# A change to a kernel

A Trainium2 kernel in raw Bass. Each change is traced through the code before it is run; then its result is given, and at the end why.

## The inputs

From the reference program:

~~~python
kernel_name = 'mk_seq_postln_d1_jaxref_r8_bf76f9'
_drawn_inputs = setup_inputs
def setup_inputs(seed: int=0):
    np.random.seed(seed)
    _w = jnp.asarray
    def _L0_attn_setup():
        import jax, jax.numpy as jnp
        import numpy as np
        DIM = 128
        HEADS = 16
        HEAD_DIM = DIM // HEADS
        FEAT = 32
        B, N = (4, 512)
        def _elu1(x):
            return jnp.where(x > 0, x + 1.0, jnp.exp(x))
        key = jax.random.key(seed)
        k_x, k_qkv, k_proj, k_wo, k_bo = jax.random.split(key, 5)
        x = jax.random.normal(k_x, (B, N, DIM), dtype=jnp.float32)
        w_qkv = jax.random.normal(k_qkv, (DIM, 3 * DIM), dtype=jnp.float32) * (1.0 / np.sqrt(DIM))
        proj_matrix = jax.random.normal(k_proj, (HEADS, HEAD_DIM, FEAT), dtype=jnp.float32) * (1.0 / np.sqrt(HEAD_DIM))
        w_out = jax.random.normal(k_wo, (DIM, DIM), dtype=jnp.float32) * (1.0 / np.sqrt(DIM))
        b_out = jax.random.normal(k_bo, (DIM,), dtype=jnp.float32) * 0.01
        return {'x': x, 'w_qkv': w_qkv, 'proj_matrix': proj_matrix, 'w_out': w_out, 'b_out': b_out}
    _L0_attn_in = _L0_attn_setup()
    def _L0_ffn_setup():
        import jax, jax.numpy as jnp
        import numpy as np
        EPS = 1e-12
        def _l2norm(v):
            n = jnp.sqrt(jnp.sum(v * v, axis=-1, keepdims=True))
            return v / jnp.maximum(n, EPS)
        key = jax.random.key(seed)
        ks = jax.random.split(key, 6)
        B, S, D, F, E = (2, 256, 128, 512, 8)
        std = 0.02
        return {'x': jax.random.normal(ks[0], (B, S, D), jnp.float32), 'Wp': jax.random.normal(ks[1], (D, D), jnp.float32) * (1.0 / np.sqrt(D)), 'sim_matrix': jax.random.normal(ks[2], (E, D), jnp.float32) * std, 'temperature': jnp.asarray(1.0, jnp.float32), 'W1': jax.random.normal(ks[3], (E, D, F), jnp.float32) * (1.0 / np.sqrt(D)), 'b1': jnp.zeros((E, F), jnp.float32), 'W2': jax.random.normal(ks[4], (E, F, D), jnp.float32) * (1.0 / np.sqrt(F)), 'b2': jnp.zeros((E, D), jnp.float32)}
    _L0_ffn_in = _L0_ffn_setup()
    _d = {'L0_attn_x': _L0_attn_in['x'], 'L0_attn_w_qkv': _L0_attn_in['w_qkv'], 'L0_attn_proj_matrix': _L0_attn_in['proj_matrix'], 'L0_attn_w_out': _L0_attn_in['w_out'], 'L0_attn_b_out': _L0_attn_in['b_out'], 'L0_ffn_Wp': _L0_ffn_in['Wp'], 'L0_ffn_sim_matrix': _L0_ffn_in['sim_matrix'], 'L0_ffn_temperature': _L0_ffn_in['temperature'], 'L0_ffn_W1': _L0_ffn_in['W1'], 'L0_ffn_b1': _L0_ffn_in['b1'], 'L0_ffn_W2': _L0_ffn_in['W2'], 'L0_ffn_b2': _L0_ffn_in['b2']}
    _x0 = _d['L0_attn_x']
    _d['L0_attn_x'] = jax.random.normal(jax.random.fold_in(jax.random.key(seed), 1), (8, 512, 128), dtype=_x0.dtype)
    del _x0
    return _d
def setup_inputs(seed=0):
    import zlib
    import numpy as np
    out = dict(_drawn_inputs(seed))
    spreads = {'L0_ffn_b1': (0.0, 0.1), 'L0_ffn_b2': (0.0, 0.1)}
    factors = {}
    for name, (base, spread) in spreads.items():
        noise = np.random.default_rng([zlib.crc32(name.encode()), seed]).standard_normal(out[name].shape)
        drawn = base * np.exp(spread * noise) if base else spread * noise
        out[name] = jnp.asarray(drawn.astype(out[name].dtype))
    for name, factor in factors.items():
        out[name] = (out[name] * factor).astype(out[name].dtype)
    return out
~~~

## The kernel

This version passes the check below. Parts that the changes do not touch are left out, as marked.

~~~python
from contextlib import ExitStack
import concourse.bass as bass
from concourse import mybir
F32 = mybir.dt.float32
F32R = mybir.dt.float32r
U32 = mybir.dt.uint32
ALU = mybir.AluOpType
ACT = mybir.ActivationFunctionType
AX = mybir.AxisListType
def build_layer(nc, x, w_qkv, proj_matrix, w_out, b_out, wp, sim, temperature, w1, b1, w2, b2, out, comb_dram):
    SEQS, N, D = x.shape
    HEADS, HD, FEAT = proj_matrix.shape
    E, _, F = w1.shape
    P = 128
    T = N // P
    NF = HEADS * FEAT
    FC = NF // P
    HC = HEADS // FC
    VW = HD + 1
    KC = HC * VW
    CH = F // P
    SLOTS = E * CH
    UNITS = SLOTS // 2
    RING = 4
    UPB = 2
    TOP = 8
    LN_EPS, DEN_EPS, NORM_EPS = 1e-5, 1e-8, 1e-12
    HEAD = 3
    LAG = 6
    HI_ON_DVE = (3, 7, 11, 15)
    assert D == P and N == 512 and NF == 512 and UNITS % RING == 0
    with ExitStack() as ctx:
        def sb(name, shape, dt=F32):
            return ctx.enter_context(nc.sbuf_tensor(name, shape, dt))
        def sem(name):
            return ctx.enter_context(nc.semaphore(name))
        ident = sb("ident", [P, P])
# ... lines 38 to 57 left out
        GW = D + E
# ... lines 59 to 63 left out
        x_tok = sb("x_tok", [P, T, D])
        xb = sb("xb", [P, T, D])
        xT_hi, xT_lo = sb("xT_hi", [P, N], F32R), sb("xT_lo", [P, N], F32R)
        v_ext = sb("v_ext", [P, T, HEADS, VW])
        expo = sb("expo", [P, 2, 2 * NF])
        k_feat = sb("k_feat", [P, T, NF])
# ... lines 70 to 74 left out
        attnT = sb("attnT", [P, N])
# ... lines 76 to 81 left out
        scores = sb("scores", [P, T, E])
# ... lines 83 to 88 left out
        comb = sb("comb", [P, T, E])
        combT = sb("combT", [E, N])
        comb_wide = sb("comb_wide", [P, E, N])
        x2T_hi, x2T_lo = sb("x2T_hi", [P, N], F32R), sb("x2T_lo", [P, N], F32R)
# ... lines 93 to 102 left out
        up_ps = [ctx.enter_context(nc.psum_tensor(f"up_ps{i}", [P, N], F32)) for i in range(UPB)]
        down_ps = [ctx.enter_context(nc.psum_tensor(f"down_ps{i}", [P, N], F32)) for i in range(2)]
        pair = [ctx.enter_context(nc.psum_tensor(f"att_ps{i}", [P, 2, N], F32)) for i in range(2)]
        A = [pair[0][:, 0, :], pair[0][:, 1, :], pair[1][:, 0, :], pair[1][:, 1, :]]
# ... lines 107 to 118 left out
        s_xT, s_xT_hi, s_xT_lo = sem("s_xT"), sem("s_xT_hi"), sem("s_xT_lo")
        s_v, s_v_ext = sem("s_v"), sem("s_v_ext")
        s_pre = sem("s_pre")
        s_exp, s_cap, s_feat = sem("s_exp"), sem("s_cap"), sem("s_feat")
        s_kv, s_kv_bd = sem("s_kv"), sem("s_kv_bd")
# ... lines 124 to 128 left out
        s_x2T, s_x2T_hi, s_x2T_lo = sem("s_x2T"), sem("s_x2T_hi"), sem("s_x2T_lo")
        s_gate, s_sq = sem("s_gate"), sem("s_sq")
        s_nc, s_in_norm = sem("s_nc"), sem("s_in_norm")
        s_scores = sem("s_scores")
        s_best, s_gap, s_tanh = sem("s_best"), sem("s_gap"), sem("s_tanh")
        s_route, s_comb = sem("s_route"), sem("s_comb")
        s_combT, s_combT_sb, s_combT_out = sem("s_combT"), sem("s_combT_sb"), sem("s_combT_out")
        s_wide = [sem(f"s_wide{e}") for e in range(E)]
        s_up, s_gelu = sem("s_up"), sem("s_gelu")
# ... lines 138 to 140 left out
        s_added = sem("s_added")
# ... lines 142 to 144 left out
        HI_ACT, HI_DVE = UNITS - len(HI_ON_DVE), len(HI_ON_DVE)
# ... lines 146 to 148 left out
        def cols(t):
            return slice(t * P, (t + 1) * P)
        def half(i):
            return slice(i * N, (i + 1) * N)
        def wait_if(eng, semaphore, value):
            if isinstance(value, int) and value <= 0:
                return
            eng.wait_ge(semaphore, value)
        def wait_apart(eng, semaphore, value):
            if isinstance(value, int):
                wait_if(eng, semaphore, value)
                return
            value = eng.to_reg(value)
            eng.wait_ge(s_const, 12)
            eng.wait_ge(semaphore, value)
        block = ctx.enter_context(nc.Block())
        @block.sync
        def _(sp):
            def load_x(b):
                wait_apart(sp, s_xT, b)
                wait_apart(sp, s_xb, b)
                sp.dma_start(x_tok[:, :, :], x_view[b]).then_inc(s_x_in, 16)
# ... lines 171 to 179 left out
            def store(b):
                wait_apart(sp, s_y, b + 1)
                sp.dma_start(out_view[b], y_out[:, :, :]).then_inc(s_out, 16)
# ... lines 183 to 205 left out
            for b in (SEQS - 2, SEQS - 1):
                spread_comb(b)
                store(b)
            sp.wait_ge(s_out, 16 * SEQS)
        @block.gpsimd
        def _(pool):
            def bias_x(b):
                pool.wait_ge(s_x_in, 16 * b + 16)
                wait_if(pool, s_ln1, 4 * (b - 1) + 1)
                nc.gpsimd.tensor_tensor(xb[:, :, :], x_tok[:, :, :],
                                        bo[:, :].unsqueeze(1).broadcast_to([P, T, D]), ALU.add).then_inc(s_xb, 1)
            def root_ln1(b):
                pool.wait_ge(s_ln1, 4 * b + 4)
                nc.gpsimd.tensor_tensor(rs1[:, :], ve1[:, :], minus_half[:, :], ALU.pow).then_inc(s_rs1, 1)
            def root_norm(b):
                pool.wait_ge(s_nc, b + 1)
                nc.gpsimd.tensor_tensor(inv_norm[:, :], norm_c[:, :], minus_half[:, :], ALU.pow).then_inc(s_in_norm, 1)
            def root_ln2(b):
                pool.wait_ge(s_ln2, 3 * b + 3)
                nc.gpsimd.tensor_tensor(rs2[:, :], ve2[:, :], minus_half[:, :], ALU.pow).then_inc(s_rs2, 1)
            def start_y(b):
                pool.wait_ge(s_x2T_lo, b + 1)
                wait_if(pool, s_yT, b)
                nc.gpsimd.tensor_tensor(yT[:, :], x2T_hi[:, :].bitcast(F32), x2T_lo[:, :].bitcast(F32), ALU.add)\
                    .then_inc(s_added, 1)
            def add_expert(b, e):
                pool.wait_ge(s_scaled, E * b + e + 1)
                pool.wait_ge(s_added, (E + 1) * b + e + 1)
                nc.gpsimd.tensor_tensor(yT[:, :], yT[:, :], scaled[:, e % 2, :], ALU.add).then_inc(s_added, 1)
            nc.gpsimd.memset(ident[:, :], 0.0).then_inc(s_const, 1)
            nc.gpsimd.memset(head_mask[:, :], 1.0).then_inc(s_const, 1)
            nc.gpsimd.memset(kv_mask[:, :], 1.0).then_inc(s_const, 1)
# ... lines 238 to 246 left out
            nc.gpsimd.affine_select(out=kv_mask[:, :], in_=kv_mask[:, :], compare_op=ALU.is_ge, fill=0.0, base=0,
                                    pattern=[[-FEAT, HC]], channel_multiplier=1).then_inc(s_const, 1)
            pool.wait_ge(s_const, 9)
            nc.gpsimd.affine_select(out=head_mask[:, :], in_=head_mask[:, :], compare_op=ALU.is_ge, fill=0.0,
                                    base=HD - 1, pattern=[[HD, HEADS]], channel_multiplier=-1).then_inc(s_const, 1)
            nc.gpsimd.affine_select(out=kv_mask[:, :], in_=kv_mask[:, :], compare_op=ALU.is_ge, fill=0.0,
                                    base=FEAT - 1, pattern=[[FEAT, HC]], channel_multiplier=-1).then_inc(s_const, 1)
            nc.gpsimd.memset(v_ext[:, :, :, :], 1.0).then_inc(s_const, 1)
            pool.wait_ge(s_sim, 3)
            nc.gpsimd.tensor_tensor(sim_s[:, 2:3], sim_s[:, 1:2], minus_half[0:E, 0:1], ALU.pow).then_inc(s_sim_root, 1)
            pool.wait_ge(s_in_wo, 32)
            bias_x(0)
            root_ln1(0)
            root_norm(0)
            start_y(0)
            def step(b):
                bias_x(b + 1)
                for e in (0, 1, 2, 3, 4):
                    add_expert(b, e)
                root_ln1(b + 1)
                for e in (5, 6, 7):
                    add_expert(b, e)
                root_norm(b + 1)
                root_ln2(b)
                start_y(b + 1)
            step(0)
            with pool.Fori(1, SEQS - 1) as b:
                step(b)
            for e in range(E):
                add_expert(SEQS - 1, e)
            root_ln2(SEQS - 1)
        @block.tensor
        def _(pe):
            def three(dst, w_hi, w_lo, m_hi, m_lo, start=True, stop=True):
                nc.tensor.matmul(dst, w_hi, m_hi, start=start, stop=False)
                nc.tensor.matmul(dst, w_hi, m_lo, start=False, stop=False)
                return nc.tensor.matmul(dst, w_lo, m_hi, start=False, stop=stop)
            def transpose_x(b):
                pe.wait_ge(s_x_in, 16 * b + 16)
                wait_if(pe, s_scores, b)
                for t in range(T):
                    mm = nc.tensor.transpose(A[0][:, cols(t)], x_tok[:, t, :], ident[:, :])
                mm.then_inc(s_xT, 1)
            def values(b):
                pe.wait_ge(s_xT_lo, b + 1)
                wait_if(pe, s_combT_sb, b)
                for t in range(T):
                    mm = three(A[1][:, cols(t)], xT_hi[:, cols(t)], xT_lo[:, cols(t)], wv_hi[:, :], wv_lo[:, :])
                mm.then_inc(s_v, 1)
            def keys(b, i):
                if i == 0:
                    wait_if(pe, s_y, b - 1)
                else:
                    pe.wait_ge(s_v_ext, b + 1)
                for j in range(2):
                    t = cols(2 * i + j)
                    mm = three(pair[1 - i][:, j, :], xT_hi[:, t], xT_lo[:, t], wk_hi[:, :], wk_lo[:, :])
                mm.then_inc(s_pre, 1)
            def queries(b, i):
                pe.wait_ge(s_feat, 4 * b + i + 1)
                for j in range(2):
                    c = cols(2 * i + j)
                    mm = three(pair[1 - i][:, j, :], wq_hi[:, c], wq_lo[:, c], xT_hi[:, :], xT_lo[:, :])
                mm.then_inc(s_pre, 1)
            def sum_keys_values(b):
                pe.wait_ge(s_feat, 4 * b + 3)
                for c in range(FC):
                    for t in range(T):
                        mm = nc.tensor.matmul(A[2][:, c * KC:(c + 1) * KC], k_feat[:, t, cols(c)],
                                              v_ext[:, t, c * HC:(c + 1) * HC, :], start=(t == 0), stop=(t == T - 1))
                mm.then_inc(s_kv, 1)
            def numerators(b):
                pe.wait_ge(s_feat, 4 * b + 4)
                pe.wait_ge(s_kv_bd, b + 1)
                for t in range(T):
                    for c in range(FC):
                        at = (t % 2 * FC + c) * KC
                        mm = nc.tensor.matmul(A[3 if t < 2 else 0][:, at:at + KC], q_feat[:, c, cols(t)],
                                              kv_bd[:, c, :, :], start=True, stop=True)
                mm.then_inc(s_num, 1)
            def transpose_attn(b):
                pe.wait_ge(s_attn, b + 1)
                for t in range(T):
                    mm = nc.tensor.transpose(A[2][:, cols(t)], attn[:, t, :, :].rearrange("p h i -> p (h i)"), ident[:, :])
                mm.then_inc(s_aT, 1)
            def mix_heads(b):
                pe.wait_ge(s_attnT, b + 1)
                for t in range(T):
                    mm = nc.tensor.matmul(A[1][:, cols(t)], attnT[:, cols(t)], wo[:, :], start=True, stop=True)
                mm.then_inc(s_mix, 1)
            def transpose_x2(b):
                pe.wait_ge(s_x2, b + 1)
                for t in range(T):
                    mm = nc.tensor.transpose(A[2][:, cols(t)], x2[:, t, :], ident[:, :])
                mm.then_inc(s_x2T, 1)
            def gate(b):
                pe.wait_ge(s_x2T_lo, b + 1)
                for t in range(T):
                    at = t % 2 * GW
                    mm = three(A[3 if t < 2 else 0][:, at:at + GW], x2T_hi[:, cols(t)], x2T_lo[:, cols(t)],
                               gate_hi[:, :], gate_lo[:, :])
                mm.then_inc(s_gate, 1)
            def transpose_comb(b):
                pe.wait_ge(s_comb, b + 1)
                for t in range(T):
                    mm = nc.tensor.matmul(A[1][0:E, cols(t)], comb[:, t, :], ident[:, :], start=True, stop=True)
                mm.then_inc(s_combT, 1)
            def transpose_y(b):
                pe.wait_ge(s_added, (E + 1) * (b + 1))
                for t in range(T):
                    mm = nc.tensor.transpose(A[2][:, cols(t)], yT[:, cols(t)], ident[:, :])
                mm.then_inc(s_yT, 1)
            def up(b, s):
                wait_if(pe, s_gelu, b * SLOTS + s - UPB + 1)
                three(up_ps[s % UPB][:, :], w1_hi[:, cols(s)], w1_lo[:, cols(s)],
                      x2T_hi[:, :], x2T_lo[:, :]).then_inc(s_up, 1)
            def down(b, s):
                e, c, u = s // CH, s % CH, s // 2
                if s % 2 == 0:
                    pe.wait_ge(s_lo, b * UNITS + u + 1)
                if c == 0:
                    wait_if(pe, s_scaled, b * E + e - 1)
                mm = three(down_ps[e % 2][:, :], w2_hi[:, cols(s)], w2_lo[:, cols(s)],
                           h_hi[:, u % RING, half(s % 2)], h_lo[:, u % RING, half(s % 2)],
                           start=(c == 0), stop=(c == CH - 1))
                if s % 2 == 1:
                    mm.then_inc(s_used, 1)
            def slot(b, s):
                up(b, s)
                if s >= LAG:
                    down(b, s - LAG)
            pe.wait_ge(s_const, 12)
            pe.wait_ge(s_in_qkv, 32)
            for i in range(2):
                mm = nc.tensor.transpose(up_ps[1][:, cols(i)], wqkv_raw[:, cols(i)], ident[:, :])
            mm.then_inc(s_wqkT_ps, 1)
            transpose_x(0)
            pe.wait_ge(s_wqkT, 1)
            pe.wait_ge(s_proj_bd, 1)
            for i in range(2):
                mm = nc.tensor.matmul(down_ps[i][:, :], wqkT[:, i, :], y_out[:, :, :].rearrange("p t d -> p (t d)"),
                                      start=True, stop=True)
            mm.then_inc(s_fold, 1)
            pe.wait_ge(s_in_gate, 48)
            pe.wait_ge(s_in_bias, 32)
# ... lines 392 to 395 left out
            nc.tensor.matmul(up_ps[0][:, P + 2 * E:P + 2 * E + SLOTS], b1_rows[:, :], ident[0:SLOTS, 0:SLOTS],
                             start=True, stop=True).then_inc(s_cols_ps, 1)
            pe.wait_ge(s_fold_lo, 3)
            values(0)
            keys(0, 0)
            keys(0, 1)
            queries(0, 0)
            queries(0, 1)
            pe.wait_ge(s_cols, 3)
            nc.tensor.matmul(up_ps[1][:, 0:E], wp_raw[:, :], simT[:, :], start=True, stop=True).then_inc(s_gfold, 1)
            sum_keys_values(0)
            numerators(0)
            transpose_attn(0)
            pe.wait_ge(s_in_wo, 32)
            mix_heads(0)
            transpose_x2(0)
            pe.wait_ge(s_gw_lo, 2)
            gate(0)
            pe.wait_ge(s_w1_lo, 1)
            for s in range(HEAD):
                slot(0, s)
            pe.wait_ge(s_w2_lo, 1)
            def step(b):
                for s in range(HEAD, SLOTS):
                    if s == 4:
                        transpose_x(b + 1)
                    if s == 5:
                        transpose_comb(b)
                    if s == 6:
                        values(b + 1)
                        keys(b + 1, 0)
                    if s == 8:
                        keys(b + 1, 1)
                    if s == 13:
                        queries(b + 1, 0)
                    if s == 14:
                        queries(b + 1, 1)
                    if s == 18:
                        sum_keys_values(b + 1)
                    if s == 20:
                        numerators(b + 1)
                    if s == 22:
                        transpose_attn(b + 1)
                    if s == 24:
                        mix_heads(b + 1)
                    slot(b, s)
                transpose_x2(b + 1)
                for s in range(SLOTS - LAG, SLOTS):
                    down(b, s)
                gate(b + 1)
                for s in range(HEAD):
                    if s == 2:
                        transpose_y(b)
                    slot(b + 1, s)
            step(0)
            with pe.Fori(1, SEQS - 1) as b:
                step(b)
            for s in range(HEAD, SLOTS):
                if s == 5:
                    transpose_comb(SEQS - 1)
                slot(SEQS - 1, s)
            for s in range(SLOTS - LAG, SLOTS):
                down(SEQS - 1, s)
            transpose_y(SEQS - 1)
        @block.scalar
        def _(act):
            def x_high(b):
                act.wait_ge(s_xT, b + 1)
                wait_if(act, s_pre, 4 * b)
                nc.scalar.activation(xT_hi[:, :], A[0], ACT.Copy).then_inc(s_xT_hi, 1)
            def exps(b, i):
                act.wait_ge(s_pre, 4 * b + i + 1)
                wait_if(act, s_feat, 4 * b + i - 1)
                nc.scalar.activation(expo[:, i % 2, :], pair[1 - i % 2][:, :, :].rearrange("p j n -> p (j n)"),
                                     ACT.Exp).then_inc(s_exp, 1)
            def attention_T(b):
                act.wait_ge(s_aT, b + 1)
                wait_if(act, s_mix, b)
                nc.scalar.activation(attnT[:, :], A[2], ACT.Copy).then_inc(s_attnT, 1)
            def x2_high(b):
                act.wait_ge(s_x2T, b + 1)
                wait_if(act, s_up, SLOTS * b)
                wait_if(act, s_added, (E + 1) * (b - 1) + 1)
                nc.scalar.activation(x2T_hi[:, :], A[2], ACT.Copy).then_inc(s_x2T_hi, 1)
            def square_norms(b):
                act.wait_ge(s_gate, b + 1)
                for t in range(T):
                    at = t % 2 * GW
                    ins = nc.scalar.activation(squares[:, t, :], A[3 if t < 2 else 0][:, at:at + D], ACT.Square,
                                               accum_out=norm_sq[:, t:t + 1])
                ins.then_inc(s_sq, 1)
            def gap_to_tanh(b):
                act.wait_ge(s_gap, b + 1)
                nc.scalar.activation(gap_tanh[:, :], gap[:, :], ACT.Tanh, scale=0.5).then_inc(s_tanh, 1)
            def comb_T(b):
                act.wait_ge(s_combT, b + 1)
                wait_if(act, s_combT_out, 16 * b)
                nc.scalar.activation(combT[:, :], A[1][0:E, :], ACT.Copy).then_inc(s_combT_sb, 1)
            def gelu(b, s):
                u = s // 2
                act.wait_ge(s_up, b * SLOTS + s + 1)
                if s % 2 == 0:
                    wait_if(act, s_lo, b * UNITS + u - RING + 1)
                nc.scalar.activation(h[:, u % RING, half(s % 2)], up_ps[s % UPB][:, :], ACT.Gelu,
                                     bias=b1_col[:, s:s + 1]).then_inc(s_gelu, 1)
            def high(b, u):
                if u in HI_ON_DVE:
                    return
                act.wait_ge(s_gelu, b * SLOTS + 2 * u + 2)
                wait_if(act, s_used, b * UNITS + u - RING + 1)
                nc.scalar.activation(h_hi[:, u % RING, :], h[:, u % RING, :], ACT.Copy).then_inc(s_hi_act, 1)
            def slot(b, s):
                gelu(b, s)
                if s % 2 == 0 and s:
                    high(b, s // 2 - 1)
            act.wait_ge(s_wqkT_ps, 1)
            nc.scalar.activation(wqkT[:, :, :].rearrange("p i d -> p (i d)"), up_ps[1][:, 0:2 * P], ACT.Copy)\
                .then_inc(s_wqkT, 1)
            nc.scalar.activation(wv_hi[:, :], wqkv_raw[:, 2 * D:3 * D], ACT.Copy).then_inc(s_fold_hi, 1)
            x_high(0)
            act.wait_ge(s_fold, 1)
            nc.scalar.activation(wk_hi[:, :], down_ps[1][:, :], ACT.Copy).then_inc(s_fold_hi, 1)
            nc.scalar.activation(wq_hi[:, :], down_ps[0][:, :], ACT.Copy).then_inc(s_fold_hi, 1)
            act.wait_ge(s_cols_ps, 1)
            nc.scalar.activation(gate_hi[:, 0:D], up_ps[0][:, 0:D], ACT.Copy).then_inc(s_gw_hi, 1)
            nc.scalar.activation(simT[:, :], up_ps[0][:, P:P + E], ACT.Copy).then_inc(s_cols, 1)
            nc.scalar.activation(b2_col[:, :], up_ps[0][:, P + E:P + 2 * E], ACT.Copy).then_inc(s_cols, 1)
            nc.scalar.activation(b1_col[:, :], up_ps[0][:, P + 2 * E:P + 2 * E + SLOTS], ACT.Copy).then_inc(s_cols, 1)
            exps(0, 0)
            exps(0, 1)
            act.wait_ge(s_in_w1, 16)
            nc.scalar.activation(w1_hi[:, :], w1_raw, ACT.Copy).then_inc(s_w1_hi, 1)
            exps(0, 2)
            exps(0, 3)
            act.wait_ge(s_gfold, 1)
            nc.scalar.activation(gate_hi[:, D:GW], up_ps[1][:, 0:E], ACT.Copy).then_inc(s_gw_hi, 1)
            act.wait_ge(s_in_w2, 16)
            nc.scalar.activation(w2_hi[:, :], w2_raw, ACT.Copy).then_inc(s_w2_hi, 1)
            attention_T(0)
            x2_high(0)
            square_norms(0)
            act.wait_ge(s_w1_lo, 1)
            for s in range(HEAD):
                slot(0, s)
                if s == 2:
                    gap_to_tanh(0)
            def step(b):
                for s in range(HEAD, SLOTS):
                    slot(b, s)
                    if s == 4:
                        x_high(b + 1)
                    if s == 5:
                        comb_T(b)
                    if s == 8:
                        exps(b + 1, 0)
                        exps(b + 1, 1)
                    if s == 14:
                        exps(b + 1, 2)
                        exps(b + 1, 3)
                    if s == 22:
                        attention_T(b + 1)
                high(b, UNITS - 1)
                x2_high(b + 1)
                square_norms(b + 1)
                for s in range(HEAD):
                    slot(b + 1, s)
                gap_to_tanh(b + 1)
            step(0)
            with act.Fori(1, SEQS - 1) as b:
                step(b)
            for s in range(HEAD, SLOTS):
                slot(SEQS - 1, s)
                if s == 5:
                    comb_T(SEQS - 1)
            high(SEQS - 1, UNITS - 1)
        @block.vector
        def _(dve):
            def x_low(b):
                dve.wait_ge(s_xT_hi, b + 1)
                nc.vector.tensor_tensor(xT_lo[:, :], A[0], xT_hi[:, :].bitcast(F32), ALU.subtract).then_inc(s_xT_lo, 1)
            def take_values(b):
                dve.wait_ge(s_v, b + 1)
                wait_if(dve, s_kv, b)
                nc.vector.tensor_copy(v_ext[:, :, :, 0:HD].rearrange("p t h i -> p (t h) i"),
                                      A[1].rearrange("p (g i) -> p g i", i=HD)).then_inc(s_v_ext, 1)
            def features(b, i):
                dve.wait_ge(s_exp, 4 * b + i + 1)
                nc.vector.tensor_scalar(expo[:, i % 2, :], expo[:, i % 2, :], 1.0, None, ALU.min).then_inc(s_cap, 1)
                dve.wait_ge(s_cap, 4 * b + i + 1)
                if i < 2:
                    wait_if(dve, s_kv, b)
                    dst = k_feat[:, 2 * i:2 * i + 2, :]
                else:
                    wait_if(dve, s_num, b)
                    dst = q_feat[:, 2 * i - 4:2 * i - 2, :]
                nc.vector.scalar_tensor_tensor(
                    out=dst.rearrange("p j n -> p (j n)"), in0=pair[1 - i % 2][:, :, :].rearrange("p j n -> p (j n)"),
                    scalar=1.0, in1=expo[:, i % 2, :], op0=ALU.add, op1=ALU.max).then_inc(s_feat, 1)
            def mask_key_values(b):
                dve.wait_ge(s_kv, b + 1)
                wait_if(dve, s_num, b)
                nc.vector.tensor_tensor(kv_bd[:, :, :, :],
                                        A[2][:, 0:FC * KC].rearrange("p (c j i) -> p c j i", c=FC, j=HC),
                                        kv_mask[:, :].unsqueeze(1).unsqueeze(3).broadcast_to([P, FC, HC, VW]),
                                        ALU.mult).then_inc(s_kv_bd, 1)
            def normalize_heads(b):
                dve.wait_ge(s_num, b + 1)
                G = 2 * HEADS
                views = [A[3][:, 0:G * VW].rearrange("p (g i) -> p g i", i=VW),
                         A[0][:, 0:G * VW].rearrange("p (g i) -> p g i", i=VW)]
                flat = den[:, :, :].rearrange("p t h -> p (t h)")
                for i, v in enumerate(views):
                    nc.vector.tensor_scalar(flat[:, i * G:(i + 1) * G], v[:, :, HD], DEN_EPS, None, ALU.add)\
                        .then_inc(s_den, 1)
                dve.wait_ge(s_den, 3 * b + 2)
                nc.vector.reciprocal(inv_den[:, :, :].rearrange("p t h -> p (t h)"), flat).then_inc(s_den, 1)
                dve.wait_ge(s_den, 3 * b + 3)
                wait_if(dve, s_aT, b)
                for i, v in enumerate(views):
                    ins = nc.vector.tensor_tensor(
                        attn[:, 2 * i:2 * i + 2, :, :].rearrange("p t h i -> p (t h) i"), v[:, :, 0:HD],
                        inv_den[:, 2 * i:2 * i + 2, :].rearrange("p t h -> p (t h)").unsqueeze(2)
                        .broadcast_to([P, G, HD]), ALU.mult)
                ins.then_inc(s_attn, 1)
# ... lines 620 to 629 left out
            def sum_and_statistics(b):
                dve.wait_ge(s_mix, b + 1)
                dve.wait_ge(s_xb, b + 1)
                nc.vector.tensor_tensor(s1[:, :, :].rearrange("p t d -> p (t d)"), A[1],
                                        xb[:, :, :].rearrange("p t d -> p (t d)"), ALU.add).then_inc(s_ln1, 1)
                dve.wait_ge(s_ln1, 4 * b + 1)
                row_statistics(lambda t: s1[:, t, :], st1, mv1, ve1, s_ln1, 4 * b + 1)
            def norm_rows(b):
                dve.wait_ge(s_rs1, b + 1)
                wait_if(dve, s_x2T, b)
                for t in range(T):
                    ins = nc.vector.tensor_scalar(x2[:, t, :], s1[:, t, :], mv1[:, t, 0:1], rs1[:, t:t + 1],
                                                  ALU.subtract, ALU.mult)
                ins.then_inc(s_x2, 1)
            def x2_low(b):
                dve.wait_ge(s_x2T_hi, b + 1)
                nc.vector.tensor_tensor(x2T_lo[:, :], A[2], x2T_hi[:, :].bitcast(F32), ALU.subtract)\
                    .then_inc(s_x2T_lo, 1)
            def guard_norms(b):
                dve.wait_ge(s_sq, b + 1)
                nc.vector.tensor_scalar(norm_c[:, :], norm_sq[:, :], NORM_EPS ** 2, None, ALU.max).then_inc(s_nc, 1)
            def top_two(b):
                dve.wait_ge(s_in_norm, b + 1)
                for i in range(2):
                    ins = nc.vector.tensor_tensor(
                        scores[:, 2 * i:2 * i + 2, :],
                        A[3 if i == 0 else 0][:, 0:2 * GW].rearrange("p (t g) -> p t g", g=GW)[:, :, D:GW],
                        inv_norm[:, 2 * i:2 * i + 2].unsqueeze(2).broadcast_to([P, 2, E]), ALU.mult)
                ins.then_inc(s_scores, 1)
                wait_apart(dve, s_scores, b + 1)
                for t in range(T):
                    ins = nc.vector.max(best[:, t, :], scores[:, t, :])
                ins.then_inc(s_best, 1)
                dve.wait_ge(s_best, b + 1)
                nc.vector.tensor_tensor(gap[:, :], best[:, :, 0], best[:, :, 1], ALU.subtract).then_inc(s_gap, 1)
                for t in range(T):
                    ins = nc.vector.max_index(best_i[:, t, :], best[:, t, :], scores[:, t, :])
                ins.then_inc(s_route, 1)
                dve.wait_ge(s_route, 3 * b + 1)
                nc.vector.tensor_tensor(chosen[:, :, :, :], iota8[:, :, :, :],
                                        best_i[:, :, 0:2].unsqueeze(3).broadcast_to([P, T, 2, E]), ALU.is_equal)
            def combine(b):
                dve.wait_ge(s_tanh, b + 1)
                nc.vector.tensor_scalar(probs[:, :, 0], gap_tanh[:, :], 0.5, 0.5, ALU.mult, ALU.add)
                nc.vector.tensor_scalar(probs[:, :, 1], gap_tanh[:, :], -0.5, 0.5, ALU.mult, ALU.add)\
                    .then_inc(s_route, 1)
                dve.wait_ge(s_route, 3 * b + 2)
                nc.vector.tensor_tensor(weighted[:, :, :, :], chosen[:, :, :, :],
                                        probs[:, :, :].unsqueeze(3).broadcast_to([P, T, 2, E]), ALU.mult)\
                    .then_inc(s_route, 1)
                dve.wait_ge(s_route, 3 * b + 3)
                wait_if(dve, s_combT, b)
                nc.vector.tensor_tensor(comb[:, :, :], weighted[:, :, 0, :], weighted[:, :, 1, :], ALU.add)\
                    .then_inc(s_comb, 1)
            def low(b, u):
                wait_if(dve, s_used, b * UNITS + u - RING + 1)
                if u in HI_ON_DVE:
                    dve.wait_ge(s_gelu, b * SLOTS + 2 * u + 2)
                    nc.vector.tensor_copy(h_hi[:, u % RING, :], h[:, u % RING, :]).then_inc(s_hi_dve, 1)
                    dve.wait_ge(s_hi_dve, b * HI_DVE + hi_rank[u])
                else:
                    dve.wait_ge(s_hi_act, b * HI_ACT + hi_rank[u])
                nc.vector.tensor_tensor(h_lo[:, u % RING, :], h[:, u % RING, :], h_hi[:, u % RING, :].bitcast(F32),
                                        ALU.subtract).then_inc(s_lo, 1)
            def scale(b, e):
                dve.wait_ge(s_used, b * UNITS + 2 * e + 2)
                dve.wait_ge(s_wide[e], 16 * b + 16)
                wait_if(dve, s_added, (E + 1) * b + (e if e >= 2 else e - 1))
                nc.vector.scalar_tensor_tensor(out=scaled[:, e % 2, :], in0=down_ps[e % 2][:, :],
                                               scalar=b2_col[:, e:e + 1], in1=comb_wide[:, e, :],
                                               op0=ALU.add, op1=ALU.mult).then_inc(s_scaled, 1)
            def last_norm(b):
                dve.wait_ge(s_yT, b + 1)
                row_statistics(lambda t: A[2][:, cols(t)], st2, mv2, ve2, s_ln2, 3 * b)
            def last_rows(b):
                dve.wait_ge(s_rs2, b + 1)
                wait_if(dve, s_out, 16 * b)
                for t in range(T):
                    ins = nc.vector.tensor_scalar(y_out[:, t, :], A[2][:, cols(t)], mv2[:, t, 0:1], rs2[:, t:t + 1],
                                                  ALU.subtract, ALU.mult)
                ins.then_inc(s_y, 1)
            def slot(b, s):
                if s % 2 == 0 and s:
                    low(b, s // 2 - 1)
                if s >= 10 and s % 4 == 2:
                    scale(b, (s - 10) // 4)
# ... lines 716 to 733 left out
            for lo, whole, hi in ((wv_lo, wqkv_raw[:, 2 * D:3 * D], wv_hi), (wk_lo, down_ps[1][:, :], wk_hi),
                                  (wq_lo, down_ps[0][:, :], wq_hi)):
                nc.vector.tensor_tensor(lo[:, :], whole, hi[:, :].bitcast(F32), ALU.subtract).then_inc(s_fold_lo, 1)
            take_values(0)
            features(0, 0)
            features(0, 1)
            dve.wait_ge(s_gw_hi, 1)
            dve.wait_ge(s_cols, 3)
            nc.vector.tensor_tensor(gate_lo[:, 0:D], up_ps[0][:, 0:D], gate_hi[:, 0:D].bitcast(F32), ALU.subtract)\
                .then_inc(s_gw_lo, 1)
            features(0, 2)
            features(0, 3)
            dve.wait_ge(s_gw_hi, 2)
            nc.vector.tensor_tensor(gate_lo[:, D:GW], up_ps[1][:, 0:E], gate_hi[:, D:GW].bitcast(F32), ALU.subtract)\
                .then_inc(s_gw_lo, 1)
            mask_key_values(0)
            normalize_heads(0)
            dve.wait_ge(s_w1_hi, 1)
            nc.vector.tensor_tensor(w1_lo[:, :], w1_raw, w1_hi[:, :].bitcast(F32), ALU.subtract).then_inc(s_w1_lo, 1)
            sum_and_statistics(0)
            norm_rows(0)
            x2_low(0)
            dve.wait_ge(s_w2_hi, 1)
            nc.vector.tensor_tensor(w2_lo[:, :], w2_raw, w2_hi[:, :].bitcast(F32), ALU.subtract).then_inc(s_w2_lo, 1)
            guard_norms(0)
            top_two(0)
            for s in range(HEAD):
                slot(0, s)
            combine(0)
            def step(b):
                for s in range(HEAD, SLOTS):
                    slot(b, s)
                    if s == 4:
                        x_low(b + 1)
                    if s == 6:
                        take_values(b + 1)
                    if s == 9:
                        features(b + 1, 0)
                    if s == 10:
                        features(b + 1, 1)
                    if s == 15:
                        features(b + 1, 2)
                    if s == 16:
                        features(b + 1, 3)
                    if s == 18:
                        mask_key_values(b + 1)
                    if s == 20:
                        normalize_heads(b + 1)
                    if s == 24:
                        sum_and_statistics(b + 1)
                    if s == 26:
                        norm_rows(b + 1)
                low(b, UNITS - 1)
                x2_low(b + 1)
                scale(b, E - 2)
                scale(b, E - 1)
                guard_norms(b + 1)
                slot(b + 1, 0)
                slot(b + 1, 1)
                top_two(b + 1)
                slot(b + 1, 2)
                last_norm(b)
                combine(b + 1)
                last_rows(b)
            step(0)
            with dve.Fori(1, SEQS - 1) as b:
                step(b)
            for s in range(HEAD, SLOTS):
                slot(SEQS - 1, s)
            low(SEQS - 1, UNITS - 1)
            scale(SEQS - 1, E - 2)
            scale(SEQS - 1, E - 1)
            last_norm(SEQS - 1)
            last_rows(SEQS - 1)
_INS = ["L0_attn_x", "L0_attn_w_qkv", "L0_attn_proj_matrix", "L0_attn_w_out", "L0_attn_b_out", "L0_ffn_Wp",
        "L0_ffn_sim_matrix", "L0_ffn_temperature", "L0_ffn_W1", "L0_ffn_b1", "L0_ffn_W2", "L0_ffn_b2"]
def kernel(**inputs):
# ... lines 811 to 816 left out
    for name in _INS:
# ... lines 818 to 821 left out
        args.append(nc.dram_tensor(f"in_{name}_dram", a.shape, _mybir.dt.from_np(a.dtype), kind="ExternalInput").ap())
    shape = inputs["L0_attn_x"].shape
    out = nc.dram_tensor("out_0_dram", shape, _mybir.dt.float32, kind="ExternalOutput").ap()
    scratch = nc.dram_tensor("comb_scratch", (inputs["L0_ffn_sim_matrix"].shape[0], shape[1]), _mybir.dt.float32,
# ... lines 826 to 830 left out
~~~

## The check

Each version is built for the chip and then run in the instruction-level simulator with its race detector on. The run must end, and the outputs must be finite and agree with the reference within bounds. A version can fail by a data race, a semaphore race, a deadlock, NaN or inf, wrong values, a read of memory that it has not written, or a refusal by the build. The simulator fills memory that was never written with NaN and refuses most reads of bytes that still belong to an earlier tile.

## Change 1, to the kernel above

~~~diff
--- before.py
+++ after.py
@@ -27,6 +27,7 @@
     LN_EPS, DEN_EPS, NORM_EPS = 1e-5, 1e-8, 1e-12
     HEAD = 3
     LAG = 6
+    AT = dict(gate=1, scores=3, tanh=6, x=3, y=4, values=6, comb=8, keys=10, kv=14, queries=16, num=20, attnT=22, mix=24)
     HI_ON_DVE = (3, 7, 11, 15)
     assert D == P and N == 512 and NF == 512 and UNITS % RING == 0
     with ExitStack() as ctx:
@@ -258,8 +259,10 @@
             bias_x(0)
             root_ln1(0)
             root_norm(0)
-            start_y(0)
-            def step(b):
+            def step(b, first=False):
+                if not first:
+                    root_ln2(b - 1)
+                start_y(b)
                 bias_x(b + 1)
                 for e in (0, 1, 2, 3, 4):
                     add_expert(b, e)
@@ -267,11 +270,11 @@
                 for e in (5, 6, 7):
                     add_expert(b, e)
                 root_norm(b + 1)
-                root_ln2(b)
-                start_y(b + 1)
-            step(0)
+            step(0, first=True)
             with pool.Fori(1, SEQS - 1) as b:
                 step(b)
+            root_ln2(SEQS - 2)
+            start_y(SEQS - 1)
             for e in range(E):
                 add_expert(SEQS - 1, e)
             root_ln2(SEQS - 1)
@@ -283,36 +286,38 @@
                 return nc.tensor.matmul(dst, w_lo, m_hi, start=False, stop=stop)
             def transpose_x(b):
                 pe.wait_ge(s_x_in, 16 * b + 16)
-                wait_if(pe, s_scores, b)
-                for t in range(T):
-                    mm = nc.tensor.transpose(A[0][:, cols(t)], x_tok[:, t, :], ident[:, :])
+                for t in range(T):
+                    mm = nc.tensor.transpose(A[1][:, cols(t)], x_tok[:, t, :], ident[:, :])
                 mm.then_inc(s_xT, 1)
             def values(b):
                 pe.wait_ge(s_xT_lo, b + 1)
-                wait_if(pe, s_combT_sb, b)
                 for t in range(T):
                     mm = three(A[1][:, cols(t)], xT_hi[:, cols(t)], xT_lo[:, cols(t)], wv_hi[:, :], wv_lo[:, :])
                 mm.then_inc(s_v, 1)
             def keys(b, i):
                 if i == 0:
                     wait_if(pe, s_y, b - 1)
+                    wait_if(pe, s_scores, b)
                 else:
                     pe.wait_ge(s_v_ext, b + 1)
+                    wait_if(pe, s_combT_sb, b)
                 for j in range(2):
                     t = cols(2 * i + j)
                     mm = three(pair[1 - i][:, j, :], xT_hi[:, t], xT_lo[:, t], wk_hi[:, :], wk_lo[:, :])
                 mm.then_inc(s_pre, 1)
             def queries(b, i):
                 pe.wait_ge(s_feat, 4 * b + i + 1)
+                if i == 1:
+                    pe.wait_ge(s_kv_bd, b + 1)
                 for j in range(2):
                     c = cols(2 * i + j)
                     mm = three(pair[1 - i][:, j, :], wq_hi[:, c], wq_lo[:, c], xT_hi[:, :], xT_lo[:, :])
                 mm.then_inc(s_pre, 1)
             def sum_keys_values(b):
-                pe.wait_ge(s_feat, 4 * b + 3)
+                pe.wait_ge(s_feat, 4 * b + 2)
                 for c in range(FC):
                     for t in range(T):
-                        mm = nc.tensor.matmul(A[2][:, c * KC:(c + 1) * KC], k_feat[:, t, cols(c)],
+                        mm = nc.tensor.matmul(A[0][:, c * KC:(c + 1) * KC], k_feat[:, t, cols(c)],
                                               v_ext[:, t, c * HC:(c + 1) * HC, :], start=(t == 0), stop=(t == T - 1))
                 mm.then_inc(s_kv, 1)
             def numerators(b):
@@ -349,7 +354,7 @@
             def transpose_comb(b):
                 pe.wait_ge(s_comb, b + 1)
                 for t in range(T):
-                    mm = nc.tensor.matmul(A[1][0:E, cols(t)], comb[:, t, :], ident[:, :], start=True, stop=True)
+                    mm = nc.tensor.matmul(A[0][0:E, cols(t)], comb[:, t, :], ident[:, :], start=True, stop=True)
                 mm.then_inc(s_combT, 1)
             def transpose_y(b):
                 pe.wait_ge(s_added, (E + 1) * (b + 1))
@@ -357,6 +362,8 @@
                     mm = nc.tensor.transpose(A[2][:, cols(t)], yT[:, cols(t)], ident[:, :])
                 mm.then_inc(s_yT, 1)
             def up(b, s):
+                if s == 0:
+                    pe.wait_ge(s_x2T_lo, b + 1)
                 wait_if(pe, s_gelu, b * SLOTS + s - UPB + 1)
                 three(up_ps[s % UPB][:, :], w1_hi[:, cols(s)], w1_lo[:, cols(s)],
                       x2T_hi[:, :], x2T_lo[:, :]).then_inc(s_up, 1)
@@ -399,11 +406,11 @@
             values(0)
             keys(0, 0)
             keys(0, 1)
-            queries(0, 0)
-            queries(0, 1)
             pe.wait_ge(s_cols, 3)
             nc.tensor.matmul(up_ps[1][:, 0:E], wp_raw[:, :], simT[:, :], start=True, stop=True).then_inc(s_gfold, 1)
+            queries(0, 0)
             sum_keys_values(0)
+            queries(0, 1)
             numerators(0)
             transpose_attn(0)
             pe.wait_ge(s_in_wo, 32)
@@ -415,43 +422,46 @@
             for s in range(HEAD):
                 slot(0, s)
             pe.wait_ge(s_w2_lo, 1)
-            def step(b):
+            def step(b, first=False):
                 for s in range(HEAD, SLOTS):
-                    if s == 4:
+                    if s == AT["x"]:
                         transpose_x(b + 1)
-                    if s == 5:
+                    if s == AT["y"] and not first:
+                        transpose_y(b - 1)
+                    if s == AT["values"]:
+                        values(b + 1)
+                    if s == AT["comb"]:
                         transpose_comb(b)
-                    if s == 6:
-                        values(b + 1)
+                    if s == AT["keys"]:
                         keys(b + 1, 0)
-                    if s == 8:
                         keys(b + 1, 1)
-                    if s == 13:
+                    if s == AT["kv"]:
+                        sum_keys_values(b + 1)
+                    if s == AT["queries"]:
                         queries(b + 1, 0)
-                    if s == 14:
                         queries(b + 1, 1)
-                    if s == 18:
-                        sum_keys_values(b + 1)
-                    if s == 20:
+                    if s == AT["num"]:
                         numerators(b + 1)
-                    if s == 22:
+                    if s == AT["attnT"]:
                         transpose_attn(b + 1)
-                    if s == 24:
+                    if s == AT["mix"]:
                         mix_heads(b + 1)
                     slot(b, s)
                 transpose_x2(b + 1)
-                for s in range(SLOTS - LAG, SLOTS):
+                for s in range(SLOTS - LAG, SLOTS - HEAD):
                     down(b, s)
-                gate(b + 1)
                 for s in range(HEAD):
-                    if s == 2:
-                        transpose_y(b)
                     slot(b + 1, s)
-            step(0)
+                    down(b, SLOTS - HEAD + s)
+                    if s == AT["gate"]:
+                        gate(b + 1)
+            step(0, first=True)
             with pe.Fori(1, SEQS - 1) as b:
                 step(b)
             for s in range(HEAD, SLOTS):
-                if s == 5:
+                if s == AT["y"]:
+                    transpose_y(SEQS - 2)
+                if s == AT["comb"]:
                     transpose_comb(SEQS - 1)
                 slot(SEQS - 1, s)
             for s in range(SLOTS - LAG, SLOTS):
@@ -462,7 +472,7 @@
             def x_high(b):
                 act.wait_ge(s_xT, b + 1)
                 wait_if(act, s_pre, 4 * b)
-                nc.scalar.activation(xT_hi[:, :], A[0], ACT.Copy).then_inc(s_xT_hi, 1)
+                nc.scalar.activation(xT_hi[:, :], A[1], ACT.Copy).then_inc(s_xT_hi, 1)
             def exps(b, i):
                 act.wait_ge(s_pre, 4 * b + i + 1)
                 wait_if(act, s_feat, 4 * b + i - 1)
@@ -490,7 +500,7 @@
             def comb_T(b):
                 act.wait_ge(s_combT, b + 1)
                 wait_if(act, s_combT_out, 16 * b)
-                nc.scalar.activation(combT[:, :], A[1][0:E, :], ACT.Copy).then_inc(s_combT_sb, 1)
+                nc.scalar.activation(combT[:, :], A[0][0:E, :], ACT.Copy).then_inc(s_combT_sb, 1)
             def gelu(b, s):
                 u = s // 2
                 act.wait_ge(s_up, b * SLOTS + s + 1)
@@ -537,42 +547,43 @@
             act.wait_ge(s_w1_lo, 1)
             for s in range(HEAD):
                 slot(0, s)
-                if s == 2:
-                    gap_to_tanh(0)
             def step(b):
                 for s in range(HEAD, SLOTS):
-                    slot(b, s)
-                    if s == 4:
+                    if s == AT["x"] + 1:
                         x_high(b + 1)
-                    if s == 5:
+                    if s == AT["tanh"]:
+                        gap_to_tanh(b)
+                    if s == AT["comb"] + 1:
                         comb_T(b)
-                    if s == 8:
+                    if s == AT["keys"]:
                         exps(b + 1, 0)
                         exps(b + 1, 1)
-                    if s == 14:
+                    if s == AT["queries"]:
                         exps(b + 1, 2)
                         exps(b + 1, 3)
-                    if s == 22:
+                    if s == AT["attnT"] + 1:
                         attention_T(b + 1)
+                    slot(b, s)
                 high(b, UNITS - 1)
                 x2_high(b + 1)
-                square_norms(b + 1)
                 for s in range(HEAD):
                     slot(b + 1, s)
-                gap_to_tanh(b + 1)
+                square_norms(b + 1)
             step(0)
             with act.Fori(1, SEQS - 1) as b:
                 step(b)
             for s in range(HEAD, SLOTS):
+                if s == AT["tanh"]:
+                    gap_to_tanh(SEQS - 1)
+                if s == AT["comb"] + 1:
+                    comb_T(SEQS - 1)
                 slot(SEQS - 1, s)
-                if s == 5:
-                    comb_T(SEQS - 1)
             high(SEQS - 1, UNITS - 1)
         @block.vector
         def _(dve):
             def x_low(b):
                 dve.wait_ge(s_xT_hi, b + 1)
-                nc.vector.tensor_tensor(xT_lo[:, :], A[0], xT_hi[:, :].bitcast(F32), ALU.subtract).then_inc(s_xT_lo, 1)
+                nc.vector.tensor_tensor(xT_lo[:, :], A[1], xT_hi[:, :].bitcast(F32), ALU.subtract).then_inc(s_xT_lo, 1)
             def take_values(b):
                 dve.wait_ge(s_v, b + 1)
                 wait_if(dve, s_kv, b)
@@ -595,7 +606,7 @@
                 dve.wait_ge(s_kv, b + 1)
                 wait_if(dve, s_num, b)
                 nc.vector.tensor_tensor(kv_bd[:, :, :, :],
-                                        A[2][:, 0:FC * KC].rearrange("p (c j i) -> p c j i", c=FC, j=HC),
+                                        A[0][:, 0:FC * KC].rearrange("p (c j i) -> p c j i", c=FC, j=HC),
                                         kv_mask[:, :].unsqueeze(1).unsqueeze(3).broadcast_to([P, FC, HC, VW]),
                                         ALU.mult).then_inc(s_kv_bd, 1)
             def normalize_heads(b):
@@ -741,12 +752,12 @@
             dve.wait_ge(s_cols, 3)
             nc.vector.tensor_tensor(gate_lo[:, 0:D], up_ps[0][:, 0:D], gate_hi[:, 0:D].bitcast(F32), ALU.subtract)\
                 .then_inc(s_gw_lo, 1)
+            mask_key_values(0)
             features(0, 2)
             features(0, 3)
             dve.wait_ge(s_gw_hi, 2)
             nc.vector.tensor_tensor(gate_lo[:, D:GW], up_ps[1][:, 0:E], gate_hi[:, D:GW].bitcast(F32), ALU.subtract)\
                 .then_inc(s_gw_lo, 1)
-            mask_key_values(0)
             normalize_heads(0)
             dve.wait_ge(s_w1_hi, 1)
             nc.vector.tensor_tensor(w1_lo[:, :], w1_raw, w1_hi[:, :].bitcast(F32), ALU.subtract).then_inc(s_w1_lo, 1)
@@ -756,50 +767,58 @@
             dve.wait_ge(s_w2_hi, 1)
             nc.vector.tensor_tensor(w2_lo[:, :], w2_raw, w2_hi[:, :].bitcast(F32), ALU.subtract).then_inc(s_w2_lo, 1)
             guard_norms(0)
-            top_two(0)
             for s in range(HEAD):
                 slot(0, s)
-            combine(0)
-            def step(b):
+            def step(b, first=False):
                 for s in range(HEAD, SLOTS):
                     slot(b, s)
-                    if s == 4:
+                    if s == AT["scores"]:
+                        top_two(b)
+                    if s == AT["x"]:
                         x_low(b + 1)
-                    if s == 6:
+                    if s == AT["y"] + 1 and not first:
+                        last_norm(b - 1)
+                    if s == AT["y"] + 2 and not first:
+                        last_rows(b - 1)
+                    if s == AT["tanh"]:
+                        combine(b)
+                    if s == AT["values"]:
                         take_values(b + 1)
-                    if s == 9:
+                    if s == AT["keys"]:
                         features(b + 1, 0)
-                    if s == 10:
                         features(b + 1, 1)
-                    if s == 15:
+                    if s == AT["kv"]:
+                        mask_key_values(b + 1)
+                    if s == AT["queries"]:
                         features(b + 1, 2)
-                    if s == 16:
                         features(b + 1, 3)
-                    if s == 18:
-                        mask_key_values(b + 1)
-                    if s == 20:
+                    if s == AT["num"]:
                         normalize_heads(b + 1)
-                    if s == 24:
+                    if s == AT["mix"]:
                         sum_and_statistics(b + 1)
-                    if s == 26:
+                    if s == AT["mix"] + 2:
                         norm_rows(b + 1)
                 low(b, UNITS - 1)
                 x2_low(b + 1)
                 scale(b, E - 2)
+                slot(b + 1, 0)
+                slot(b + 1, 1)
+                slot(b + 1, 2)
                 scale(b, E - 1)
                 guard_norms(b + 1)
-                slot(b + 1, 0)
-                slot(b + 1, 1)
-                top_two(b + 1)
-                slot(b + 1, 2)
-                last_norm(b)
-                combine(b + 1)
-                last_rows(b)
-            step(0)
+            step(0, first=True)
             with dve.Fori(1, SEQS - 1) as b:
                 step(b)
             for s in range(HEAD, SLOTS):
                 slot(SEQS - 1, s)
+                if s == AT["scores"]:
+                    top_two(SEQS - 1)
+                if s == AT["y"] + 1:
+                    last_norm(SEQS - 2)
+                if s == AT["y"] + 2:
+                    last_rows(SEQS - 2)
+                if s == AT["tanh"]:
+                    combine(SEQS - 1)
             low(SEQS - 1, UNITS - 1)
             scale(SEQS - 1, E - 2)
             scale(SEQS - 1, E - 1)
~~~

### Trace

1. The diff, in order.
 - `AT` is a slot schedule. `SLOTS=32`, `UNITS=16`, `E=8`, `SEQS=8`.
 - Pool: `root_ln2(b-1)` and `start_y(b)` open step b, and an epilogue pair is added.
 - PE: `transpose_x` moves A[0] to A[1] and loses its `s_scores` wait. `values` loses `s_combT_sb`; `keys` gains both waits. `queries(.,1)` gains `s_kv_bd`. The key-value sum moves A[2] to A[0] and waits for two features. The comb transpose moves A[1] to A[0]. `up(b,0)` waits `s_x2T_lo`.
 - PE order: the prologue is reordered, `transpose_y(b-1)` goes to s=4 of step b, and the last three downs are interleaved with the next head; gate follows at s=1.
 - ACT: banks follow; helpers run before their slot; `square_norms` follows the head slots; tanh at s=6.
 - DVE: banks follow; `top_two`, `last_norm`, `last_rows` and `combine` move into the next step at 3, 5, 6, 6.

2. Bank A[1]. Is `transpose_x(b+1)` at s=3 free to write without `s_scores`? The last user was `mix_heads(b)`, read by `s1 = A[1] + xb`. `transpose_x2(b)` waits `s_x2 >= b+1`, raised by `norm_rows(b)` later on DVE, and PE passed it. `values(b+1)` overwrites A[1] after `s_xT_lo >= b+2`; `x_low` itself waited for ACT's `s_xT_hi`. Both readers are done. `keys(b+1,1)` waits `s_v_ext >= b+2`, which covers `take_values`.

3. Bank A[0]. Gate(b) leaves scores there, read by `square_norms(b)` and `top_two(b)`. `transpose_comb(b)` waits `s_comb >= b+1`; that increment follows `top_two(b)`, which followed `s_in_norm`, `s_nc` and `s_sq`. `keys(b+1,1)` overwrites after `wait_if(pe, s_combT_sb, b)` with b+1, so after `comb_T(b)`. The sum waits `s_feat >= 4(b+1)+2`: features 0 and 1 have read A[2..3] and A[0..1], each after its exps. `queries(b+1,1)` overwrites A[0] only after `s_kv_bd >= b+2`, when the mask has read it. The four 36-column groups in that bank run one after another, so a later `start` disturbs no open group.

4. Banks A[2], A[3]. `transpose_y(b-1)` at s=4 overwrites the x2 transpose. Its readers ended before `s_x2T_lo >= b+1`, which `up(b,0)` waits for. `keys(b+1,0)` waits `s_y >= b` (from `last_rows(b-1)`) and `s_scores >= b+1`; both banks are free. Numerators wait `s_feat >= 4(b+1)+4`. Gate(b+1) overwrites A[3] and A[0] after `transpose_x2(b+1)` waited for `s_x2`, past `normalize_heads(b+1)`.

5. x2T. Can `x2_high(b+1)` overwrite under a reader? It waits `s_up >= 32(b+1)`, and gate(b) sits before up(b,2). It also waits `s_added >= 9b+1`, which is `start_y(b)`. DVE's low write follows `s_x2T_hi`. `start_y(b)` needs `s_yT >= b`, supplied at s=4 of step b, well before. No missing order here.

6. Step b, slots 3 to 10, for a cycle. DVE s=3: `top_two(b)` needs `root_norm(b)`, which pool ran at the end of step b-1 after adds 5, 6, 7. `x_low(b+1)` needs ACT at s=4 before gelu 4, and PE s=3 supplied `s_xT`. PE s=4 waits `s_added >= 9b`, already reached. DVE s=5 does statistics; pool's first action roots them; DVE s=6 writes rows. ACT s=6 tanh has `s_gap`. Combine raises `s_comb`, PE transposes at 8, ACT copies at 9 before gelu 9, and PE keys at 10 proceeds.
 DVE `scale(b,0)` in slot 10 needs `s_used >= 16b+2`: down(b,3) ran in PE slot 9. At slot 10 DVE's `low(b,4)` waits for ACT high 4, after gelu 10, after up 10, after both keys. ACT's two exps wait only for `s_feat` 4b+3 and 4b+4, old values, so features being later closes no circle.

7. Slots 14 to 26. PE 14 needs features from DVE slot 10. PE 16's second query needs the mask at DVE 14, whose needs include the sum at PE 14, high 6, and down(b,7), which is done at slot 13. ACT 16's exps need `s_feat` +1 and +2. At 20, 22, 23 and 24 numerators, attention transpose, copy and mix chain forward. Pool runs add 4 before `root_ln1(b+1)`; `scale(b,4)` is in DVE slot 26, ahead of `norm_rows`, so the root arrives.

8. Tail. PE does down 26, 27, 28. Down 28 has c=0, e=7 and waits `s_scaled >= 8b+6`: scale 5 is in DVE slot 30. Up(b+1,0) needs `x2_low(b+1)`, which precedes scale 6 on DVE. Down 30 needs `low(b,15)`, earlier still. Up(b+1,2) needs gelu(b+1,0), whose `s_lo >= 16b+13` is met. DVE slot(b+1,2) waits for high(b+1,0): its `s_used >= 16b+13` is down 25. Scale 7 wants `s_used` 16b+16, so down 31, which waits on neither scale 6 nor 7. Head slots use rings 0 and 1 while downs 29 to 31 use rings 2 and 3. `square_norms` then feeds `guard_norms` and pool's `root_norm`. It flows.

9. Small buffers. Does `square_norms(b+1)` overwrite `norm_sq` before `guard_norms(b)`? Gate(b+1) waits for `x2_low(b+1)`, later on DVE. `inv_norm` is rewritten after `s_nc >= b+2`, past `top_two(b)`. `gap` is rewritten after `combine(b-1)` saw tanh. `rs2` and `ve2` alternate through `last_rows`. `kv_bd`, `k_feat` and `v_ext` keep `s_num` and `s_kv` waits. `chosen` is followed by `probs` with an increment and a wait at 3b+2. The Trainium skill's VectorE page warns that same-engine reads after writes need a semaphore; that later increment is on an instruction after `chosen` in a strict FIFO engine.

10. Prologue and ends. The gfold write to `up_ps[1]` follows `s_cols >= 3`; ACT supplies it before exps, and wqkT was read earlier. Features 0 and 1, then `mask_key_values(0)`, precede features 2 and 3, matching PE's order. `step(0, first=True)` skips b=-1. The loop covers 1 to 6; sequence 6's normalization is in the epilogues of Pool, PE and DVE, and the rest of sequence 7's routing in those of PE, ACT and DVE. `transpose_y(7)` needs `s_added` 72, reachable only after DVE passed `last_rows(6)`. Counts of `s_added`, 9 per sequence, are unchanged.

11. SP. `spread_comb` and its loop are left out. `load_x(b+2)` waits `s_xT`, `s_xb >= b+2`, both reached in step b. `store(b)` now completes only in step b+1, at s=6. Does `load_x(b+2)` come behind `store(b)`? If so, `transpose_x(b+2)` at s=3 of step b+1 would block the y path. The printed lines do not show that order. With the load first, `store(b-1)` is satisfied at s=6 of step b, before `spread_comb(b)` is needed at s=9. This cannot be settled and is not counted as a fault.

12. Every printed reuse has an ordering chain and no printed cycle appears. The riskiest new access is the key-value sum in A[0] against the second query; `pe.wait_ge(s_kv_bd, b + 1)` closes it. The remaining doubt is a deadlock through the unseen SP order. The forecast is a pass.

Verdict before the run: it passes the check (chance of passing: 84 in 100).

### Result

The version passed the check.

## Why change 1 passed

A near version failed with a data race:

~~~text
RaceCondition: Single-core race (core 0)
READ(x2T_hi) without proper synchronization with prior op WRITE(x2T_hi) which is Activation instruction #75, but this READ is only synchronized with Activation instructions through #73.
Prior Instruction I-1873 : ACT Activation wait:S[s_added]>=1 out=[dt.float32r@x2T_hi_set:[[512, 128], [1, 512]]] in=[dt.float32@att_ps1_set:[[1024, 128], [1, 512]], 0, 1, 0] func=ActivationFunctionType.Copy  update:S[s_x2T_hi]++1
[cut]
~~~

From that version to this one:

~~~diff
--- before.py
+++ after.py
@@ -363,4 +363,6 @@
                 mm.then_inc(s_yT, 1)
             def up(b, s):
+                if s == 0:
+                    pe.wait_ge(s_x2T_lo, b + 1)
                 wait_if(pe, s_gelu, b * SLOTS + s - UPB + 1)
                 three(up_ps[s % UPB][:, :], w1_hi[:, cols(s)], w1_lo[:, cols(s)],
~~~

The easiest place to break was the first expert matmul of the next sequence. In the old tail `gate(b + 1)` ran before `slot(b + 1, 0)`, and its `pe.wait_ge(s_x2T_lo, b + 1)` also protected `up`, which has no such wait of its own. The change puts `gate(b + 1)` after `slot(b + 1, 1)` (`gate=1`), so `up(b + 1, 0)` and `up(b + 1, 1)` would read `x2T_hi` and `x2T_lo` with no wait before them that covers the writes of these two. The new `pe.wait_ge(s_x2T_lo, b + 1)` under `if s == 0:` closes this: `x2_low` waits for `s_x2T_hi`, so one wait covers both halves.

The near version lacks exactly that wait. Its message names the ACT copy into `x2T_hi` with `wait:S[s_added]>=1`, which is `x2_high(1)`, since `(E + 1) * (b - 1) + 1` is 1 for b = 1. The reader is synchronized only through ACT #73, while the write is #75. The reader is not named in what is printed; it is likely the first matmul of `up(1, 0)`. The prologue keeps `gate(0)` ahead of slot 0. The rule comes from the code and the message: PE must wait for the copy that produced its operand.

On a chip. No chip run of this version is shown, and a pass in the simulator leaves that open.

The trace in hindsight. The forecast was right. Steps 4 and 8 name the deciding wait, but only for reuse of A[2] and for deadlock. Step 5 tests overwriting under a reader, and no step asks whether `up(b,0)` could read too early once gate moved, so the main risk is closed only in part.
Step 6: "already reached" is not guaranteed. 9b is the last add of sequence b-1, behind scale 7, and no PE wait before s=4 requires it; it is simply reached without a cycle.
Step 6: "wait only for `s_feat`" is false. The exps also wait for `s_pre` 4b+5 and 4b+6, raised by both keys on PE before up 10.
Step 11 rested on left-out SP lines; the pass settles its deadlock doubt.

To carry over. When a block that waits for an operand is moved behind other readers on the same engine, list every reader that relied on that wait and check that the first one now has its own.
